# Layer-normed cross-attention with residual, then top-2 routed mixture of experts

A Trainium2 kernel in raw Bass, and a series of changes to it. Each change is traced through the code, then its result is given.

`attention` walks eight batch items in a software pipeline: `iterate` calls each engine's `step` for every item and unit, and `x1` collects the residual sums in SBUF. In its last steps `x1_norm`, `x1_scale` and the `take_...` stages normalise each `x1[:, f]` and rank the experts of each token, leaving `route` and `top_at`. `experts` then takes each token's first two, ranks the tokens with matmuls into `rank_ps`, builds a block table in `table_ps` from `row_hot` and `entries`, and runs gathered blocks of 128 rows through the expert weights. Weights and rows are split into a high and a low part to keep precision. Counting semaphores, waited on by hand, order all engines, and the vector engine also uses them to order its own reads after its own writes.

## The inputs

The reference program's inputs, by name, type and shape:

~~~text
x: float32 [8, 256, 512]
ctx_2048: float32 [8, 256, 512]
L0_xattn_Wq: float32 [256, 256]
L0_xattn_bq: float32 [256]
L0_xattn_Wk: float32 [256, 256]
L0_xattn_bk: float32 [256]
L0_xattn_Wv: float32 [256, 256]
L0_xattn_bv: float32 [256]
L0_xattn_Wo: float32 [256, 256]
L0_xattn_bo: float32 [256]
L0_ffn_Wg: float32 [8, 512]
L0_ffn_W1: float32 [8, 256, 512]
L0_ffn_W2: float32 [8, 512, 256]
L0_ffn_W3: float32 [8, 256, 512]
L0_ffn_bias: float32 [8]
~~~

## The kernel

This version passes the check below. Parts that the changes do not touch are left out, as marked.

~~~python
import concourse.bass as bass
from concourse import mybir
from contextlib import ExitStack
F32 = mybir.dt.float32
F32R = mybir.dt.float32r
BF16 = mybir.dt.bfloat16
U32 = mybir.dt.uint32
ALU = mybir.AluOpType
ACT = mybir.ActivationFunctionType
AX = mybir.AxisListType
P = 128
B, C, T = 8, 256, 512
H, HD = 16, 16
CT = C // P
TT = T // P
UNITS, UH = 4, 4
SLOTS = UH * TT
PARTS = 3
QROWS = 6 * HD
KROWS = QROWS + PARTS
VW = 32
K_GROUPS = ((0, 3), (3, 2), (5, 1))
Q_GROUPS = ((0, 0, 3), (3, 1, 2), (5, 2, 1))
STACK_DMAS = len(K_GROUPS) + len(Q_GROUPS)
LAG = UNITS + 1
SCALE = 1.0 / HD ** 0.5
EPS = 1e-5
E, FF = 8, 256
KT = T // P
FT = FF // P
TOKENS = B * C
TILES = TOKENS // P
TOP = 2
WG_COLS = 32
MIN_BLOCKS = 2
BLOCKS = TOP * TOKENS // P + MIN_BLOCKS * E
TABLE = BLOCKS + 1
SHIFT = P.bit_length() - 1
PLANES = 3
CHUNKS = 4
CHUNK = TOP * TILES // CHUNKS
TOP_STEPS = 4
def attention(nc, x, ctx_in, wq, bq, wk, bk, wv, bv, wo, bo, wg, bias, x1, route, top_at, xn_stored, x1_stored,
              q_scratch, o_scratch, r_scratch, xn_rows, out):
    es = ExitStack()
    with es:
        def sb(name, shape, dt):
            return es.enter_context(nc.sbuf_tensor(name, shape, dt))
        def ps(name, shape):
            return es.enter_context(nc.psum_tensor(name, shape, F32))
        def sem(name):
            return es.enter_context(nc.semaphore(name))
# ... lines 53 to 133 left out
        def x1_at(n, ct):
            v = x1[:, bass.ds(n, 1), ct, :]
            return v.rearrange("p o t -> p (o t)")
        def iterate(engine, step):
            for n in (0, 1):
                for u in range(UNITS):
                    step(n, n % 2, u, n // 2)
            with engine.Fori(1, 3) as i:
                for par in range(2):
                    for u in range(UNITS):
                        step(2 * i + par, par, u, i)
            for n in (6, 7, 8, 9):
                for u in range(UNITS):
                    step(n, n % 2, u, n // 2)
        def late(n, first):
            return n >= first if isinstance(n, int) else 2 >= first
        def early(n, last):
            return n <= last if isinstance(n, int) else 5 <= last
        def routes(n, u, ahead=0):
            f = UNITS * (n - B) + u + ahead if isinstance(n, int) else -1
            return f if 0 <= f < B - 1 else None
        def unit_runs(n, u):
            return not isinstance(n, int) or 0 <= UNITS * n + u - LAG < UNITS * B
        block = es.enter_context(nc.Block())
        @block.sync
        def _(sp):
            def load_x(m, par):
                sp.dma_start(x1[:, bass.ds(m, 1), :, :].rearrange("p o c t -> p (o c) t"),
                             x[bass.ds(m, 1)].rearrange("o (c p) t -> p (o c) t", p=P)).then_inc(x_loaded[par], 16)
# ... lines 163 to 171 left out
            def load_stack(m, par, i, u):
                if late(m, 2):
                    sp.wait_ge(pv_done, UNITS * TT * (m - 2) + TT * (u + 1))
                if u == 0:
                    sp.wait_ge(parts_stored[par], 16 * i + 16)
                heads = slice(UH * u, UH * (u + 1))
                for g, count in K_GROUPS:
                    src = rows[bass.ds(m, 1), 1, 0:HD * count, heads, :]
# ... lines 180 to 197 left out
            def load_den(m):
# ... lines 199 to 210 left out
                for ct in range(CT):
                    src = r_scratch[bass.ds(m, 1), 8 * ct:8 * (ct + 1), :].rearrange("o (h r) t -> (o h) r t", r=1)
                    sp.dma_start(r_heads[:, ct, :], src.to_broadcast([8, HD, T])).then_inc(heads_loaded, 16)
            for name, src in (("wq", wq), ("wk", wk), ("wv", wv), ("wo", wo)):
                sp.dma_start(w_sb[name][:, :, :], src.rearrange("(c p) o -> p c o", p=P)).then_inc(w_loaded[name], 16)
# ... lines 216 to 223 left out
            sp.dma_start(wg_sb[:, :, 0:E], wg.rearrange("(k p) e -> p k e", p=P)).then_inc(route_loaded, 16)
            sp.dma_start(bias_row[:, :], bias.to_broadcast([P, E])).then_inc(route_loaded, 16)
            store_parts(0, 0)
            load_stack(0, 0, 0, 0)
            load_stack(0, 0, 0, 1)
            def store_x1(f):
                sp.wait_ge(wo_done, 1 + CT * (f + 1))
                sp.dma_start(out[f].rearrange("(c p) t -> p c t", p=P), x1[:, f, :, :]).then_inc(x1_stored, 16)
            def store_x1n(f):
# ... lines 233 to 235 left out
            def step(n, par, u, i):
                f = routes(n, u)
                if unit_runs(n, u - 1) and u >= 0:
                    store_o(n, u)
                if f is not None:
                    store_x1(f)
                    if f:
                        store_x1n(f - 1)
                if u == 0 and early(n, 5):
                    load_x(n + 2, par)
                if u == 2 and early(n, 6):
                    load_stack(n + 1, 1 - par, i + par, 0)
                if u == 3 and early(n, 6):
                    load_stack(n + 1, 1 - par, i + par, 1)
                if u == 0 and early(n, 7):
                    load_stack(n, par, i, 2)
                if u == 1 and early(n, 7):
                    load_stack(n, par, i, 3)
                if u == 1 and late(n, 2):
                    load_den(n - 2)
                if u == 1 and early(n, 6):
                    store_parts(n + 1, 1 - par)
                if u == 0 and late(n, 1) and early(n, 8):
                    load_m_rows(n - 1, 1 - par)
                if u == 3 and early(n, 5):
                    sp.wait_ge(v_ready, 2 * (n + 1))
                    load_ctx(n + 2, par)
# ... lines 263 to 266 left out
        def _(pool):
# ... lines 268 to 275 left out
            def norm_scale(m):
                pool.wait_ge(eps_added, m + 1)
                nc.gpsimd.tensor_tensor(rstd[:, :], var_eps[:, :], minus_half[:, :], ALU.pow).then_inc(rstd_ready, 1)
            def split(m):
                pool.wait_ge(part1, m + 1)
                nc.gpsimd.tensor_tensor(qk[:, :, :], qk[:, :, :], parts[:, :, 0, :], ALU.subtract).then_inc(rest1, 1)
                pool.wait_ge(part2, m + 1)
                nc.gpsimd.tensor_tensor(parts[:, :, 2, :], qk[:, :, :], parts[:, :, 1, :],
                                        ALU.subtract).then_inc(part3, 1)
            def normalize(m):
                pool.wait_ge(heads_loaded, 2 * CT * 16 * (m + 1))
                pool.wait_ge(wo_ready, CT * m + 1)
                nc.gpsimd.tensor_tensor(o_norm[:, :, :], o_heads[:, :, :], r_heads[:, :, :],
                                        ALU.mult).then_inc(on_ready, 1)
            norm_scale(0)
            norm_scale(1)
            split(0)
            def x1_scale(f):
                pool.wait_ge(x1_eps_added, f + 1)
                nc.gpsimd.tensor_tensor(rstd_e[:, :], var_eps_e[:, :], minus_half[:, :], ALU.pow
                                        ).then_inc(x1_rstd_ready, 1)
            def step(n, par, u, i):
                if u == 1 and early(n, 6):
                    split(n + 1)
                if u == 2 and late(n, 2):
                    normalize(n - 2)
                if u == 3 and early(n, 5):
                    norm_scale(n + 2)
                if routes(n, u, 1) is not None:
                    x1_scale(routes(n, u, 1))
            iterate(pool, step)
            x1_scale(B - 1)
        @block.scalar
        def _(act):
            def evacuate_qk(m, j):
                act.wait_ge(qk_ready, 4 * m + j + 1)
                if j == 0 and late(m, 1):
                    act.wait_ge(part3, m)
                bias = (bq_sb, bk_sb)[j // CT][:, j % CT:j % CT + 1]
                nc.scalar.activation(qk[:, j // CT, T * (j % CT):T * (j % CT + 1)], misc[:, :], ACT.Identity,
                                     bias=bias).then_inc(qk_done, 1)
            def evacuate_v(m, par, j):
                act.wait_ge(v_ready, 2 * m + j + 1)
                if j == 0 and late(m, 2):
                    act.wait_ge(pv_done, UNITS * TT * (m - 1))
                nc.scalar.copy(v_sb[par][:, 2 * j:2 * j + 2, :, 0:HD],
                               misc[:, :].rearrange("p (s h k) -> p s h k", s=2, h=H)).then_inc(v_done, 1)
# ... lines 323 to 333 left out
            def step(n, par, u, i):
                tc = UNITS * n + u - LAG
                for pair in range(SLOTS // 2):
                    if unit_runs(n, u):
                        g = (SLOTS // 2) * tc + pair
                        act.wait_ge(st_ready, g + 1)
                        if pair % 2 == 0 and late(tc, 1):
                            act.wait_ge(pv_done, TT * (tc - 1) + pair // 2 + 1)
                        half = 2 * (pair % 2)
                        nc.scalar.activation(probs[:, pair // 2, half:half + 2, :], st_ps[pair % 2][:, :, :], ACT.Exp,
                                             scale=SCALE).then_inc(exp_done, 1)
                    if pair == 2 and unit_runs(n, u - 1):
                        evacuate_o(tc - 1, n, u)
                    if early(n, 6) and u == 0 and pair in (2, 4, 6):
                        evacuate_qk(n + 1, pair // 2 - 1)
                    if early(n, 6) and u == 1 and pair == 2:
                        evacuate_qk(n + 1, 3)
                    if early(n, 7) and u == 2 and pair in (2, 5):
                        evacuate_v(n, par, pair // 4)
                if routes(n, u) is not None:
                    route_exp(routes(n, u))
# ... lines 355 to 357 left out
        def _(dve):
            def norm_stats(m, par, i):
# ... lines 360 to 366 left out
                dve.wait_ge(mv_ready, CT * (m + 1))
                nc.vector.tensor_scalar(var_eps[:, :], mean_var[:, :, 1], EPS, None, ALU.add).then_inc(eps_added, 1)
            def norm_apply(m):
                dve.wait_ge(rstd_ready, m + 1)
                if late(m, 1):
                    dve.wait_ge(qk_ready, 4 * (m - 1) + CT)
                for ct in range(CT):
                    nc.vector.tensor_scalar(xn[:, ct, :], x1_at(m, ct), mean_var[:, ct, 0:1], rstd[:, ct:ct + 1],
                                            ALU.subtract, ALU.mult).then_inc(xn_ready, 1)
            def round_first(m, par, i):
                dve.wait_ge(qk_done, 4 * (m + 1))
# ... lines 378 to 392 left out
                nc.vector.tensor_copy(m_parts[:, 1, :], m_rest[:, 0, :]).then_inc(m_part2, 1)
                dve.wait_ge(m_part2, m + 1)
                nc.vector.tensor_tensor(m_parts[:, 2, :], m_rest[:, 0, :], m_parts[:, 1, :],
                                        ALU.subtract).then_inc(m_done, 1)
            def add_residual(m, ot):
                dve.wait_ge(wo_ready, 1 + CT * m + ot + 1)
                nc.vector.scalar_tensor_tensor(out=x1_at(m, ot), in0=misc[:, :], scalar=bout[:, ot:ot + 1],
                                               in1=x1_at(m, ot), op0=ALU.add, op1=ALU.add).then_inc(wo_done, 1)
            def x1_norm(f):
                dve.wait_ge(wo_done, 1 + CT * (f + 1))
                for ct in range(CT):
                    nc.vector.bn_stats(stats_e[:, ct, :], x1[:, f, ct, :]).then_inc(x1_stats_ready, 1)
                dve.wait_ge(x1_stats_ready, CT * (f + 1))
                for ct in range(CT):
                    nc.vector.bn_aggr(mean_var_e[:, ct, :], stats_e[:, ct, :]).then_inc(x1_mv_ready, 1)
                dve.wait_ge(x1_mv_ready, CT * (f + 1))
                nc.vector.tensor_scalar(var_eps_e[:, :], mean_var_e[:, :, 1], EPS, None, ALU.add
                                        ).then_inc(x1_eps_added, 1)
                dve.wait_ge(x1_rstd_ready, f + 1)
                if f == 0:
                    dve.wait_ge(v_ready, 2 * B)
                    dve.wait_ge(part3, B)
                if f >= 2:
                    dve.wait_ge(xn_stored[f % 2], 16 * (f // 2))
                for ct in range(CT):
                    nc.vector.tensor_scalar(x1n[:, f % 2, ct, :], x1[:, f, ct, :], mean_var_e[:, ct, 0:1],
                                            rstd_e[:, ct:ct + 1], ALU.subtract, ALU.mult).then_inc(x1n_ready, 1)
            def take_x1t(f):
                for ct in range(CT):
# ... lines 422 to 427 left out
            def take_logits(f):
                dve.wait_ge(logits_ready, f + 1)
                parts_of = s_ps[1][:, 0:C].rearrange("p (c k e) -> p c k e", c=CT, k=KT)[:, :, :, 0:E]
                nc.vector.tensor_reduce(logits[:, :, :], parts_of.rearrange("p c k e -> p c e k"), AX.X, ALU.add
                                        ).then_inc(logits_done, 1)
            def take_top(f):
                rows = slice(CT * f, CT * (f + 1))
                dve.wait_ge(exp_neg_done, f + 1)
                nc.vector.tensor_scalar(exp_neg_1[:, :, :], exp_neg[:, :, :], 1.0, None, ALU.add
                                        ).then_inc(top_steps, 1)
                dve.wait_ge(top_steps, TOP_STEPS * f + 1)
                nc.vector.reciprocal(route[:, rows, :], exp_neg_1[:, :, :]).then_inc(top_steps, 1)
                dve.wait_ge(top_steps, TOP_STEPS * f + 2)
                nc.vector.tensor_tensor(score[:, :, :], route[:, rows, :],
                                        bias_row[:, :].rearrange("p (o e) -> p o e", o=1).to_broadcast([P, CT, E]),
                                        ALU.add).then_inc(top_steps, 1)
                dve.wait_ge(top_steps, TOP_STEPS * f + 3)
                for ct in range(CT):
                    last = nc.vector.max(top[:, ct, :], score[:, ct, :])
                last.then_inc(top_steps, 1)
                dve.wait_ge(top_steps, TOP_STEPS * (f + 1))
                for ct in range(CT):
                    nc.vector.max_index(top_at[:, CT * f + ct, :], top[:, ct, :], score[:, ct, :])
# ... lines 451 to 453 left out
            dve.wait_ge(wo_ready, 1)
            nc.vector.tensor_tensor(bout[:, :], misc[:, 0:CT], bo_sb, ALU.add).then_inc(wo_done, 1)
            norm_stats(0, 0, 0)
            norm_apply(0)
            norm_stats(1, 1, 0)
            norm_apply(1)
            round_first(0, 0, 0)
            round_second(0)
            def step(n, par, u, i):
                f = routes(n, u)
                if f == 0:
                    dve.wait_ge(route_loaded, 32)
                if early(n, 7) and u == 0 and late(n, 2):
                    dve.wait_ge(m_ready, n - 1)
                for slot in range(SLOTS):
                    if early(n, 7):
                        dve.wait_ge(s_ready, SLOTS * (UNITS * n + u) + slot + 1)
                        col = SLOTS * u + slot
                        nc.vector.tensor_reduce(neg_max[par][:, col:col + 1], s_ps[slot % 2][:, :], AX.X, ALU.max,
                                                negate=True).then_inc(max_done, 1)
                    if u == 0 and slot == 3 and late(n, 1) and early(n, 8):
                        split_max(n - 1)
                    if u == 1 and early(n, 6):
                        if slot == 7:
                            round_first(n + 1, 1 - par, i + par)
                        if slot == 13:
                            round_second(n + 1)
                    if u == 2 and slot == 0 and late(n, 2):
                        dve.wait_ge(den_loaded, 16 * (n - 1))
                        nc.vector.reciprocal(rden[:, :], den[:, :]).then_inc(rden_ready, 1)
                    if u == 3 and early(n, 5):
                        if slot == 1:
                            norm_stats(n + 2, par, i + 1)
                        if slot == 4:
                            norm_apply(n + 2)
                    if u == 3 and slot in (7, 13) and late(n, 2):
                        add_residual(n - 2, slot // 13)
                    if f is not None:
                        if slot == 6:
                            take_x1t(f)
                        if slot == 10:
                            take_logits_t(f)
                        if slot == 14:
                            take_logits(f)
                        if slot == 15:
                            take_top(f)
                if routes(n, u, 1) is not None:
                    x1_norm(routes(n, u, 1))
            iterate(dve, step)
            for stage in (x1_norm, take_x1t, take_logits_t, take_logits, take_top):
                stage(B - 1)
        @block.tensor
        def _(pe):
            def project_qk(m, par, i, j):
                which, ct_out = j // CT, j % CT
                w, src = (w_sb["wq"], xn) if which == 0 else (w_sb["wk"], ctx_sb[:, par])
                if j == 0:
                    pe.wait_ge(xn_ready, CT * (m + 1))
# ... lines 512 to 519 left out
                for ct in range(CT):
                    last = nc.tensor.matmul(misc[:, :], w[:, ct, P * ct_out:P * (ct_out + 1)], src[:, ct, :],
                                            start=(ct == 0), stop=(ct == CT - 1))
                last.then_inc(qk_ready, 1)
# ... lines 524 to 537 left out
            def project_out(m, ot):
                if ot == 0:
# ... lines 540 to 542 left out
                    else:
                        pe.wait_ge(m_rest1, B)
                pe.wait_ge(wo_done, 1 + CT * m + ot)
                for ct in range(CT):
                    last = nc.tensor.matmul(misc[:, :], w_sb["wo"][:, ct, P * ot:P * (ot + 1)], o_norm[:, ct, :],
                                            start=(ct == 0), stop=(ct == CT - 1))
                last.then_inc(wo_ready, 1)
            def wait_to_transpose(m):
                pe.wait_ge(max_done, UNITS * SLOTS * (m + 1))
                pe.wait_ge(v_done, 2 * (m + 1))
                if late(m, 2):
                    pe.wait_ge(wo_done, 1 + CT * (m - 1))
            def transpose_max(par):
                nc.tensor.transpose(misc[0:H * TT, 0:P], neg_max[par][:, :], ident[:, :]).then_inc(m_ready, 1)
            def weigh_values(tc, u, par, st):
                pe.wait_ge(exp_done, (SLOTS // 2) * tc + 2 * (st + 1))
# ... lines 559 to 595 left out
            pe.wait_ge(const_ready, 4)
            pe.wait_ge(wo_done, 1)
            for j in range(2 * CT):
                project_qk(0, 0, 0, j)
            def step(n, par, u, i):
# ... lines 601 to 607 left out
                for slot in range(SLOTS):
# ... lines 609 to 611 left out
                    if early(n, 7):
# ... lines 613 to 616 left out
                        nc.tensor.matmul(s_ps[slot % 2][:, :], qs[par][0:QROWS, h, P * tt:P * (tt + 1)],
                                         ks[par][0:QROWS, h, :], start=True, stop=True).then_inc(s_ready, 1)
                    if unit_runs(n, u):
                        pair, half = slot // 2, slot % 2
# ... lines 621 to 655 left out
def experts(nc, x1, route, top_at, xn_stored, x1_stored, xn_rows, w1, w3, w2, out):
    es = ExitStack()
    with es:
        def sb(name, shape, dt):
            return es.enter_context(nc.sbuf_tensor(name, shape, dt))
        def ps(name, shape):
            return es.enter_context(nc.psum_tensor(name, shape, F32))
        def sem(name):
            return es.enter_context(nc.semaphore(name))
# ... lines 665 to 670 left out
        ident = sb("ident2", [P, P], F32)
        pause = sb("pause", [P, 3], F32)
        zero = sb("zero", [P, 1], F32)
        lanes = sb("lanes", [P, P], F32)
        token_1 = sb("token_1", [P, TILES], F32)
        below = sb("below", [P, P], BF16)
        ones = sb("ones", [P, P], BF16)
        top_lane = sb("top_lane", [P, TOP, TILES], F32)
        chosen = sb("chosen", [P, TOP, TILES, E], F32)
        mask = sb("mask", [P, 2 * TILES + 1, E], BF16)
        picked = sb("picked", [P, TOP, TILES, E], F32)
        top_route = sb("top_route", [P, TOP, TILES], F32)
        total = sb("total", [P, TILES], F32)
        rtotal = sb("rtotal", [P, TILES], F32)
        weight = sb("weight", [P, TOP, TILES], F32)
        weight_hi = sb("weight_hi", [P, TOP, TILES], F32R)
        weight_lo = sb("weight_lo", [P, TOP, TILES], F32)
        rounded = sb("rounded", [P, E], U32)
        blocks_i = sb("blocks_i", [P, E], U32)
# ... lines 690 to 700 left out
        row_hot = sb("row_hot", [P, TOP * TILES, P], F32R)
        block_hot = sb("block_hot", [P, TOP * TILES, BLOCKS], F32)
        entries = sb("entries", [P, TOP * TILES, PLANES, BLOCKS], F32R)
        weight_part = sb("weight_part", [P, BLOCKS], F32)
        empty = sb("empty", [P, BLOCKS], F32)
        ids = sb("ids", [P, 2 * TABLE], U32)
# ... lines 707 to 739 left out
        def f32(ap):
            return ap.bitcast(F32)
# ... lines 742 to 762 left out
        def _(sp):
            def load(e):
                sp.dma_start(w13_raw[:, :, 0:FF], w1[bass.ds(e, 1)].rearrange("o (k p) f -> p (o k) f", p=P)
                             ).then_inc(raw_loaded, 16)
                sp.dma_start(w13_raw[:, :, FF:2 * FF], w3[bass.ds(e, 1)].rearrange("o (k p) f -> p (o k) f", p=P)
                             ).then_inc(raw_loaded, 16)
                sp.dma_start(w2_raw[:, :, :], w2[bass.ds(e, 1)].rearrange("o (k p) t -> p (o k) t", p=P)
                             ).then_inc(raw_loaded, 16)
            load(0)
            with sp.Fori(1, E) as e:
                sp.wait_ge(w13_cut, e)
                sp.wait_ge(w2_cut, e)
                load(e)
        @block.gpsimd
        def _(pool):
            nc.gpsimd.dma_start(out[B - 1].rearrange("(c p) t -> p c t", p=P), x1[:, B - 1, :, :]
                                ).then_inc(out_written, 16)
            nc.gpsimd.memset(zero[:, :], 0.0)
            nc.gpsimd.memset(ones[:, :], 1.0)
            nc.gpsimd.memset(below[:, :], 1.0).then_inc(below_ones, 1)
            nc.gpsimd.memset(ident[:, :], 0.0).then_inc(ident_zero, 1)
            pool.wait_ge(ident_zero, 1)
            nc.gpsimd.affine_select(out=ident[:, :], in_=ident[:, :], compare_op=ALU.not_equal, fill=1.0, base=0,
                                    pattern=[[-1, P]], channel_multiplier=1).then_inc(consts, 1)
            pool.wait_ge(below_ones, 1)
            nc.gpsimd.affine_select(out=below[:, :], in_=below[:, :], compare_op=ALU.is_gt, fill=0.0, base=0,
                                    pattern=[[1, P]], channel_multiplier=-1).then_inc(consts, 1)
            nc.gpsimd.iota(lanes[:, :], pattern=[[1, P]], base=0, channel_multiplier=0,
                           allow_small_or_imprecise_dtypes=True).then_inc(consts, 1)
            nc.gpsimd.iota(token_1[:, :], pattern=[[P, TILES]], base=1, channel_multiplier=1,
                           allow_small_or_imprecise_dtypes=True).then_inc(consts, 1)
            nc.gpsimd.memset(rows[:, :], 0.0).then_inc(rows_zero, 1)
            nc.gpsimd.memset(ids[:, BLOCKS:TABLE], 2 * TOKENS - 1).then_inc(ids_empty, 1)
            pool.wait_ge(blocks_hot, 1)
            for k in range(TOP):
                js = slice(TILES * k, TILES * (k + 1))
                nc.gpsimd.tensor_tensor(entries[:, js, 0, :], block_hot[:, js, :],
                                        token_1[:, :].rearrange("p (i o) -> p i o", o=1).to_broadcast(
                                            [P, TILES, BLOCKS]), ALU.mult).then_inc(tokens_entered, 1)
            def gather(b):
                nc.gpsimd.tensor_copy(id_in[:, :], ids[:, bass.ds(b, 1)]).then_inc(id_in_ready, 1)
                pool.wait_ge(id_in_ready, b + 1)
                nc.gpsimd.tensor_tensor(pause[:, 0:1], zero[:, :], zero[:, :], ALU.add)
                for stored in xn_stored:
                    pool.wait_ge(stored, 16 * (B // 2))
                nc.gpsimd.indirect_dma_start(rows[:, :], None, in_rows,
                                             bass.IndirectOffsetOnAxis(ap=id_in[:, 0:1], axis=0),
                                             bounds_check=TOKENS - 1, oob_is_err=False).then_inc(gathered, 16)
            def scatter(b):
                pool.wait_ge(out_written, 16 * (b + 1))
                nc.gpsimd.tensor_copy(id_out[:, :], ids[:, bass.ds(b, 1)]).then_inc(id_out_ready, 1)
                pool.wait_ge(y_done, b + 1)
                pool.wait_ge(id_out_ready, b + 1)
                nc.gpsimd.tensor_tensor(pause[:, 1:2], zero[:, :], zero[:, :], ALU.add)
                nc.gpsimd.indirect_dma_start(out_rows, bass.IndirectOffsetOnAxis(ap=id_out[:, 0:1], axis=0),
                                             y_sb[:, :], None, bounds_check=TOKENS - 1, oob_is_err=False,
                                             compute_op=ALU.add).then_inc(out_written, 16)
            pool.wait_ge(spans_ready, 3)
            pool.wait_ge(table_ready, 1)
# ... lines 822 to 837 left out
        def _(act):
            def cut_w13(e, par):
                act.wait_ge(raw_loaded, 48 * (e + 1))
                nc.scalar.copy(w13_hi[par][:, :, :], w13_raw[:, :, :]).then_inc(w13_hi_cut, 1)
            def cut_w2(e, par):
                nc.scalar.copy(w2_hi[par][:, :, :], w2_raw[:, :, :]).then_inc(w2_hi_cut, 1)
            cut_w13(0, 0)
            cut_w2(0, 0)
            act.wait_ge(spans_ready, 3)
            def split_rows(b):
                act.wait_ge(t_ready, b + 1)
                nc.scalar.copy(xb_hi[:, :, :], t_ps[:, :].rearrange("p (k t) -> p k t", k=KT)
                               ).then_inc(xb_hi_done, 1)
            def take_y(b):
                act.wait_ge(out_written, 16 * (b + 1))
                act.wait_ge(y_ready, b + 1)
                nc.scalar.copy(y_sb[:, :], y_ps[:, :]).then_inc(y_done, 1)
            def step(b, e, par, opens, started, has_next):
                act.wait_ge(h_ready, b + 1)
                nc.scalar.activation(silu[:, :], h_ps[:, 0:FF], ACT.Silu).then_inc(silu_done, 1)
                split_rows(b + 1)
                if opens and has_next:
                    cut_w13(e + 1, 1 - par)
                if started:
                    take_y(b - 1)
                act.wait_ge(gt_ready, b + 1)
                nc.scalar.copy(gt_hi[:, :, :], gt_ps[:, :, :]).then_inc(gt_hi_done, 1)
                if opens and has_next:
                    cut_w2(e + 1, 1 - par)
            split_rows(0)
            over_blocks(act, step)
            take_y(load_tail(act) + 1)
        @block.vector
        def _(dve):
            def cut_w13(e, par):
                dve.wait_ge(w13_hi_cut, e + 1)
                nc.vector.tensor_tensor(w13_lo[par][:, :, :], w13_raw[:, :, :], f32(w13_hi[par][:, :, :]),
                                        ALU.subtract).then_inc(w13_cut, 1)
            def cut_w2(e, par):
                dve.wait_ge(w2_hi_cut, e + 1)
                nc.vector.tensor_tensor(w2_lo[par][:, :, :], w2_raw[:, :, :], f32(w2_hi[par][:, :, :]),
                                        ALU.subtract).then_inc(w2_cut, 1)
            nc.vector.memset(mask[:, 0:TILES, :], 0.0).then_inc(mask_ready, 1)
            nc.vector.memset(mask[:, 2 * TILES, :], 0.0).then_inc(mask_ready, 1)
            for i in range(4):
                nc.vector.memset(sums[i][:, 0:E // 2 + 1], 0.0).then_inc(sums_zero, 1)
            count = [0]
            def link(instruction):
                count[0] += 1
                instruction.then_inc(chain, 1)
                dve.wait_ge(chain, count[0])
            def spread(ap, shape):
                return ap.to_broadcast(shape)
            every = [P, TILES, E]
            both = [P, TOP, TILES, E]
            dve.wait_ge(consts, 4)
            link(nc.vector.tensor_copy(top_lane[:, :, :], top_at[:, :, 0:TOP].rearrange("p i k -> p k i")))
            link(nc.vector.tensor_tensor(
                chosen[:, :, :, :].rearrange("p k i e -> p (k i) e"),
                spread(lanes[:, 0:E].rearrange("p (o e) -> p o e", o=1), [P, TOP * TILES, E]),
                spread(top_lane[:, :, :].rearrange("p k (i o) -> p (k i) o", o=1), [P, TOP * TILES, E]), ALU.is_equal))
            nc.vector.tensor_tensor(mask[:, TILES:2 * TILES, :], chosen[:, 0, :, :], chosen[:, 1, :, :], ALU.add
                                    ).then_inc(mask_ready, 1)
            for k in range(TOP):
                nc.vector.tensor_tensor(picked[:, k, :, :], chosen[:, k, :, :], route[:, :, :],
                                        ALU.mult).then_inc(chain, 1)
            count[0] += TOP
            dve.wait_ge(chain, count[0])
            link(nc.vector.tensor_reduce(top_route[:, :, :].rearrange("p k i -> p (k i)"),
                                         picked[:, :, :, :].rearrange("p k i e -> p (k i) e"), AX.X, ALU.add))
            link(nc.vector.tensor_tensor(total[:, :], top_route[:, 0, :], top_route[:, 1, :], ALU.add))
            link(nc.vector.reciprocal(rtotal[:, :], total[:, :]))
            link(nc.vector.tensor_tensor(weight[:, :, :], top_route[:, :, :],
                                         spread(rtotal[:, :].rearrange("p (o i) -> p o i", o=1), [P, TOP, TILES]),
                                         ALU.mult))
            link(nc.vector.tensor_copy(weight_hi[:, :, :], weight[:, :, :]))
            link(nc.vector.tensor_tensor(weight_lo[:, :, :], weight[:, :, :], f32(weight_hi[:, :, :]), ALU.subtract))
            cut_w13(0, 0)
            cut_w2(0, 0)
            dve.wait_ge(rank_ready, 1)
            link(nc.vector.tensor_scalar(rounded[:, :], rank_ps[:, TILES, :], float(P - 1), None, ALU.add))
            link(nc.vector.tensor_scalar(blocks_i[:, :], rounded[:, :], SHIFT, None, ALU.logical_shift_right))
            link(nc.vector.tensor_scalar(blocks_f[:, :], blocks_i[:, :], float(MIN_BLOCKS), None, ALU.max))
            dve.wait_ge(sums_zero, 4)
            ahead = E // 2 + 1
            link(nc.vector.tensor_copy(sums[0][:, ahead:ahead + E], blocks_f[:, :]))
            for i in range(3):
                back = 1 << i
# ... lines 926 to 928 left out
            nc.vector.tensor_copy(spans[:, E:2 * E], start[:, 0:E]).then_inc(spans_ready, 1)
            nc.vector.tensor_scalar(spans[:, 2 * E:2 * E + 1], start[:, E:E + 1], -2.0, None,
                                    ALU.add).then_inc(spans_ready, 1)
            link(nc.vector.scalar_tensor_tensor(
                out=place[:, :, :], in0=spread(start[:, 0:E].rearrange("p (o e) -> p o e", o=1), every),
                scalar=float(P), in1=rank_ps[:, 0:TILES, :], op0=ALU.mult, op1=ALU.add))
            for k in range(TOP):
                nc.vector.tensor_tensor(picked[:, k, :, :], chosen[:, k, :, :], place[:, :, :],
                                        ALU.mult).then_inc(chain, 1)
            count[0] += TOP
            dve.wait_ge(chain, count[0])
            link(nc.vector.tensor_reduce(slot_f[:, :], picked[:, :, :, :].rearrange("p k i e -> p (k i) e"),
                                         AX.X, ALU.add))
            link(nc.vector.tensor_copy(slot_i[:, :], slot_f[:, :]))
            link(nc.vector.tensor_scalar(block_i[:, :], slot_i[:, :], SHIFT, None, ALU.logical_shift_right))
            link(nc.vector.tensor_scalar(row_i[:, :], slot_i[:, :], P - 1, None, ALU.bitwise_and))
            link(nc.vector.tensor_copy(block_f[:, :], block_i[:, :]))
            link(nc.vector.tensor_copy(row_f[:, :], row_i[:, :]))
            hot = [P, TOP * TILES, BLOCKS]
            nc.vector.tensor_tensor(block_hot[:, :, :], spread(lanes[:, 0:BLOCKS].rearrange("p (o b) -> p o b", o=1), hot),
                                    spread(block_f[:, :].rearrange("p (j o) -> p j o", o=1), hot), ALU.is_equal
                                    ).then_inc(blocks_hot, 1)
            dve.wait_ge(blocks_hot, 1)
            for plane, part in ((1, f32(weight_hi[:, :, :])), (2, weight_lo[:, :, :])):
                nc.vector.tensor_tensor(entries[:, :, plane, :], block_hot[:, :, :],
                                        spread(part.rearrange("p k (i o) -> p (k i) o", o=1), hot),
                                        ALU.mult).then_inc(weights_entered, 1)
            for chunk in range(CHUNKS):
                js = slice(CHUNK * chunk, CHUNK * (chunk + 1))
                hot = [P, CHUNK, P]
                nc.vector.tensor_tensor(row_hot[:, js, :], spread(lanes[:, :].rearrange("p (o b) -> p o b", o=1), hot),
                                        spread(row_f[:, js].rearrange("p (j o) -> p j o", o=1), hot),
                                        ALU.is_equal).then_inc(rows_hot, 1)
            dve.wait_ge(table_summed, 1)
            link(nc.vector.tensor_scalar(empty[:, :], table_ps[:, 0, :], 0.0, float(2 * TOKENS),
                                         ALU.is_equal, ALU.mult))
            nc.vector.scalar_tensor_tensor(out=ids[:, 0:BLOCKS], in0=empty[:, :], scalar=-1.0, in1=table_ps[:, 0, :],
                                           op0=ALU.add, op1=ALU.add).then_inc(table_ready, 1)
            link(nc.vector.tensor_copy(weight_part[:, :], table_ps[:, 2, :]))
            link(nc.vector.tensor_tensor(block_weight[:, 0:BLOCKS], weight_part[:, :], table_ps[:, 1, :], ALU.add))
            dve.wait_ge(spans_ready, 3)
            def split_rows(b):
# ... lines 971 to 973 left out
            def step(b, e, par, opens, started, has_next):
                dve.wait_ge(silu_done, b + 1)
                nc.vector.scalar_tensor_tensor(out=g[:, :], in0=silu[:, :], scalar=block_weight[:, bass.ds(b, 1)],
                                               in1=h_ps[:, FF:2 * FF], op0=ALU.mult, op1=ALU.mult).then_inc(g_done, 1)
                split_rows(b + 1)
                if opens and has_next:
                    cut_w13(e + 1, 1 - par)
                dve.wait_ge(gt_hi_done, b + 1)
                nc.vector.tensor_tensor(gt_lo[:, :, :], gt_ps[:, :, :], f32(gt_hi[:, :, :]),
                                        ALU.subtract).then_inc(gt_done, 1)
                if opens and has_next:
                    cut_w2(e + 1, 1 - par)
            split_rows(0)
            over_blocks(dve, step)
        @block.tensor
        def _(pe):
            pe.wait_ge(consts, 2)
            pe.wait_ge(mask_ready, 3)
            for back in range(TILES + 1):
                last = nc.tensor.matmul(rank_ps[:, :, :], ones[:, :] if back else below[:, :],
                                        mask[:, TILES - back:2 * TILES + 1 - back, :],
                                        start=(back == 0), stop=(back == TILES))
            last.then_inc(rank_ready, 1)
            pe.wait_ge(tokens_entered, TOP)
            pe.wait_ge(weights_entered, 2)
            for j in range(TOP * TILES):
                if j % CHUNK == 0:
                    pe.wait_ge(rows_hot, j // CHUNK + 1)
                last = nc.tensor.matmul(table_ps[:, :, :].rearrange("p w b -> p (w b)"), row_hot[:, j, :],
                                        entries[:, j, :, :].rearrange("p w b -> p (w b)"),
                                        start=(j == 0), stop=(j == TOP * TILES - 1))
            last.then_inc(table_summed, 1)
            def turn_rows(b):
                pe.wait_ge(gathered, 16 * (b + 1))
                for kt in range(KT):
                    last = nc.tensor.transpose(t_ps[:, P * kt:P * (kt + 1)], rows[:, P * kt:P * (kt + 1)],
                                               ident[:, :])
                last.then_inc(t_ready, 1)
            def down(b, par):
                pe.wait_ge(gt_done, b + 1)
                for ft in range(FT):
                    for gt, w in ((gt_hi, w2_hi), (gt_hi, w2_lo), (gt_lo, w2_hi)):
                        last = nc.tensor.matmul(y_ps[:, :], gt[:, ft, :], w[par][:, ft, :],
                                                start=(ft == 0 and gt is gt_hi and w is w2_hi),
                                                stop=(ft == FT - 1 and gt is gt_lo))
                last.then_inc(y_ready, 1)
            def step(b, e, par, opens, started, has_next):
                if opens:
                    pe.wait_ge(w13_cut, e + 1)
                    pe.wait_ge(w2_cut, e + 1)
                pe.wait_ge(xb_done, b + 1)
                for kt in range(KT):
                    for x, w in ((xb_hi, w13_hi), (xb_hi, w13_lo), (xb_lo, w13_hi)):
                        last = nc.tensor.matmul(h_ps[:, :], x[:, kt, :], w[par][:, kt, :],
                                                start=(kt == 0 and x is xb_hi and w is w13_hi),
                                                stop=(kt == KT - 1 and x is xb_lo))
                last.then_inc(h_ready, 1)
                turn_rows(b + 1)
                if started:
                    down(b - 1, 1 - par if opens else par)
                pe.wait_ge(g_done, b + 1)
                for ft in range(FT):
                    last = nc.tensor.transpose(gt_ps[:, ft, :], g[:, P * ft:P * (ft + 1)], ident[:, :])
                last.then_inc(gt_ready, 1)
            pe.wait_ge(spans_ready, 3)
            turn_rows(0)
            over_blocks(pe, step)
            down(load_tail(pe) + 1, 1)
def xattn_moe(nc, x, ctx_in, wq, bq, wk, bk, wv, bv, wo, bo, wg, w1, w3, w2, bias, out):
    q_scratch = nc.dram_tensor("q_scratch", [B, 2, PARTS, HD, H, T], BF16, kind="Internal").ap()
    o_scratch = nc.dram_tensor("o_scratch", [B, UNITS, P, T], F32, kind="Internal").ap()
    r_scratch = nc.dram_tensor("r_scratch", [B, H, T], F32, kind="Internal").ap()
    xn_rows = nc.dram_tensor("xn_rows", [B, C, T], F32, kind="Internal").ap()
    with (nc.sbuf_tensor("x1", [P, B, CT, T], F32) as x1, nc.sbuf_tensor("route", [P, TILES, E], F32) as route,
          nc.sbuf_tensor("top_at", [P, TILES, E], U32) as top_at,
          nc.semaphore("xn_stored0") as xn_stored0, nc.semaphore("xn_stored1") as xn_stored1,
          nc.semaphore("x1_stored") as x1_stored):
# ... lines 1051 to 1054 left out
def kernel(x, ctx_2048, L0_xattn_Wq, L0_xattn_bq, L0_xattn_Wk, L0_xattn_bk, L0_xattn_Wv, L0_xattn_bv,
# ... lines 1056 to 1062 left out
    def column(v):
        return np.asarray(v).reshape(CT, P).T
# ... lines 1065 to 1076 left out
    args = [nc.dram_tensor(k, v.shape, mybir.dt.from_np(v.dtype), kind="ExternalInput").ap() for k, v in arrays.items()]
    out = nc.dram_tensor("out", [B, C, T], F32, kind="ExternalOutput").ap()
# ... lines 1079 to 1081 left out
~~~

## The check

Each version is built for the chip and then run in the instruction-level simulator with its race detector on. The run must end, and the outputs must be finite and agree with the reference within bounds. A version can fail by a data race (a PSUM bank conflict among them), a semaphore race, a deadlock, NaN or inf, wrong values, a read of memory that it has not written, or a refusal by the build. The simulator fills memory that was never written with NaN and refuses most reads of bytes that still belong to an earlier tile.

## Change 1, to the kernel above

~~~diff
--- before.py
+++ after.py
@@ -949,12 +949,12 @@
                                     spread(block_f[:, :].rearrange("p (j o) -> p j o", o=1), hot), ALU.is_equal
                                     ).then_inc(blocks_hot, 1)
             dve.wait_ge(blocks_hot, 1)
-            for plane, part in ((1, f32(weight_hi[:, :, :])), (2, weight_lo[:, :, :])):
-                nc.vector.tensor_tensor(entries[:, :, plane, :], block_hot[:, :, :],
-                                        spread(part.rearrange("p k (i o) -> p (k i) o", o=1), hot),
-                                        ALU.mult).then_inc(weights_entered, 1)
             for chunk in range(CHUNKS):
                 js = slice(CHUNK * chunk, CHUNK * (chunk + 1))
+                for plane, part in ((1, f32(weight_hi[:, :, :])), (2, weight_lo[:, :, :])):
+                    nc.vector.tensor_tensor(entries[:, js, plane, :], block_hot[:, js, :],
+                                            spread(part.rearrange("p k (i o) -> p (k i) o", o=1)[:, js, :],
+                                                   [P, CHUNK, BLOCKS]), ALU.mult).then_inc(weights_entered, 1)
                 hot = [P, CHUNK, P]
                 nc.vector.tensor_tensor(row_hot[:, js, :], spread(lanes[:, :].rearrange("p (o b) -> p o b", o=1), hot),
                                         spread(row_f[:, js].rearrange("p (j o) -> p j o", o=1), hot),
~~~

The vector engine now writes planes 1 and 2 of `entries` one chunk at a time, interleaved with `row_hot`, instead of in two whole-plane multiplies. Two things are to be checked: whether the sliced `part` view gives each chunk its own weights, and whether the tensor engine's waits on `weights_entered` and `rows_hot` order every chunk's `entries` writes before the matmuls that read them.

`part` is `[P, TOP, TILES]`, and `rearrange("p k (i o) -> p (k i) o", o=1)` numbers its columns j = 16k + i, the numbering that `entries[:, js, plane, :]` and `block_hot[:, js, :]` use. `CHUNK` is 2 * 16 / 4 = 8, so `[:, js, :]` takes columns 0–7, 8–15, 16–23 and 24–31. Each j of planes 1 and 2 is written once, with its own weight.

Per chunk the vector engine issues two `entries` writes, then the `row_hot` write with `.then_inc(rows_hot, 1)`. Of eight increments, `pe.wait_ge(weights_entered, 2)` now covers only chunk 0. The matmul at j = 8c also passes `pe.wait_ge(rows_hot, j // CHUNK + 1)`, and increment c + 1 belongs to an instruction behind both writes of chunk c.

The Trainium skill's page "PSUM — Partial Sum Buffer" states that VectorE's queue is strict FIFO and that an attached update fires on completion, so those writes come before the matmuls. Plane 0 keeps its two increments under `pe.wait_ge(tokens_entered, TOP)`. Every operand is ordered and every awaited count is reached.

Verdict: it passes the check.

Result: the version passed the check.

## Change 2, to the kernel above

~~~diff
--- before.py
+++ after.py
@@ -794,11 +794,12 @@
             nc.gpsimd.memset(rows[:, :], 0.0).then_inc(rows_zero, 1)
             nc.gpsimd.memset(ids[:, BLOCKS:TABLE], 2 * TOKENS - 1).then_inc(ids_empty, 1)
             pool.wait_ge(blocks_hot, 1)
-            for k in range(TOP):
-                js = slice(TILES * k, TILES * (k + 1))
+            for chunk in range(CHUNKS):
+                js = slice(CHUNK * chunk, CHUNK * (chunk + 1))
+                i0 = CHUNK * chunk % TILES
                 nc.gpsimd.tensor_tensor(entries[:, js, 0, :], block_hot[:, js, :],
-                                        token_1[:, :].rearrange("p (i o) -> p i o", o=1).to_broadcast(
-                                            [P, TILES, BLOCKS]), ALU.mult).then_inc(tokens_entered, 1)
+                                        token_1[:, i0:i0 + CHUNK].rearrange("p (i o) -> p i o", o=1).to_broadcast(
+                                            [P, CHUNK, BLOCKS]), ALU.mult).then_inc(tokens_entered, 1)
             def gather(b):
                 nc.gpsimd.tensor_copy(id_in[:, :], ids[:, bass.ds(b, 1)]).then_inc(id_in_ready, 1)
                 pool.wait_ge(id_in_ready, b + 1)
~~~

GpSimd now fills plane 0 of `entries` in `CHUNKS` multiplies of `CHUNK` columns rather than in `TOP` multiplies of `TILES` columns. Two things are to be checked: whether `i0` selects the slice of `token_1` that belongs to each chunk's `js`, and whether the tensor engine's wait on `tokens_entered` covers every plane-0 write that its `table_ps` matmuls read.

`CHUNK` is 8 and `TILES` is 16, so `CHUNK * chunk % TILES` gives `i0` = 0, 8, 0, 8 for `js` starting at 0, 8, 16 and 24. Column j of `entries` stands for choice j // 16 and tile j % 16, and `token_1[:, i]` holds the numbers of tile i. The slice `token_1[:, i0:i0 + CHUNK]` therefore carries the right tokens for each chunk.

Each of the four multiplies ends in `.then_inc(tokens_entered, 1)`, so the full count is 4. The tensor engine still has `pe.wait_ge(tokens_entered, TOP)`, which passes at 2, when GpSimd has written j = 0 to 15. The loop over 32 matmuls then waits only on `rows_hot`, which the vector engine raises after its `row_hot` writes and which says nothing about GpSimd.

At j = 16 the matmul passes `rows_hot` of 3 and reads all three planes of `entries[:, 16, :, :]`. Plane 0 of that column is written by GpSimd's third multiply, which no wait covers. The read of `entries` races with that write.

Verdict: it fails with a data race.

Result: the version failed with a data race.

~~~text
RaceCondition: Single-core race (core 0)
READ(entries) without proper synchronization with prior op WRITE(entries) which is Pool instruction #65, but this READ is only synchronized with Pool instructions through #64.
Prior Instruction I-6236 :  PL TensorTensor out=[dt.float32r@entries_set+2304:[[4608, 128], [144, 8], [1, 48]]] in=[dt.float32@block_hot_set+768:[[1536, 128], [1, 384]], dt.float32@token_1_set:[[16, 128], [1, 8], [0, 48]]] op=AluOpType.mult  update:S[tokens_entered]++1
Current Instruction I-7273 :  PE Matmult wait:S[rows_hot]>=3 out=[dt.float32@table_ps_set:[[144, 128], [1, 144]]] in=[dt.float32r@entries_set+2304:[[4608, 128], [1, 144]], dt.float32r@row_hot_set+2048:[[4096, 128], [1, 128]]] start_tensor_calc=False stop_tensor_calc=False tile_size=(128, 128) tile_position=(0, 0) 
~~~

## Change 3, to the kernel above

~~~diff
--- before.py
+++ after.py
@@ -497,8 +497,8 @@
                             take_logits(f)
                         if slot == 15:
                             take_top(f)
-                if routes(n, u, 1) is not None:
-                    x1_norm(routes(n, u, 1))
+                if routes(n, u, 1) == 0:
+                    x1_norm(0)
             iterate(dve, step)
             for stage in (x1_norm, take_x1t, take_logits_t, take_logits, take_top):
                 stage(B - 1)
~~~

The call at the end of the vector engine's `step` now runs `x1_norm` only when `routes(n, u, 1)` is 0. Two things are to be checked: whether every `f` from 1 to `B - 2` still gets its `x1n` before `take_x1t(f)` depends on it, and whether `x1_eps_added` still reaches the count that each `x1_scale(f)` awaits.

`routes(7, 3, 1)` is 0, so `x1_norm(0)` runs at the end of step (7, 3) and brings `x1n_ready` to `CT` = 2. At the ends of steps (8, 0) to (9, 1) the value is 1 to 6, and no call is made. Step (8, 1) has f = 1 and at slot 6 issues `take_x1t(1)`, which depends on the `x1n` of f = 1, hence on a third `x1n_ready`. The one remaining call, `x1_norm(B - 1)`, stands after `iterate(dve, step)`, behind the parked `take_x1t(1)`.

`x1_eps_added` rises once per `x1_norm`, so it stands at 1. At the end of step (8, 0) GpSimd enters `x1_scale(1)`, which awaits 2. The next increment lies inside `x1_norm(7)`, behind the parked vector engine, so GpSimd parks as well.

The tail could not proceed either: `x1_norm(7)` awaits `x1_stats_ready` of `CT` * 8 = 16, against 2 + 2 = 4 increments. Step (8, 1) comes first in the vector program, so the deadlock closes there.

Verdict: it deadlocks.

Result: the version deadlocked.

~~~text
DeadlockException: Deadlock detected!
simulate(): machine quiescent with 40 timeline(s) still parked — deadlock:
  core 0 I-1686: parked on SemWait { wait: SyncWait { sync_type: semaphore, id: 143, ant_name: Some("st_ready"), wait_mode: sem_ge_imm, wait_value: Some(228), wait_reg: None }, receive_overhead_ns: 8 }
  core 0 I-1688: parked on DeviceAcquire { device: Engine { engine: Activation, component: WAIT_STAGE }, role: OTHER, parts: DeviceParts { mask: 65535, mode: 0 } }
  core 0 I-3173: parked on SemWait { wait: SyncWait { sync_type: semaphore, id: 163, ant_name: Some("x1t_ready"), wait_mode: sem_ge_imm, wait_value: Some(3), wait_reg: None }, receive_overhead_ns: 7 }
  core 0 I-3175: parked on DeviceAcquire { device: Engine { engine: DVE, component: WAIT_STAGE }, role: OTHER, parts: DeviceParts { mask: 65535, mode: 0 } }
[cut]
~~~
